# A change to a kernel

A Trainium2 kernel in Tile. Each change is traced through the code before it is run; then its result is given, and at the end why.

## The inputs

The reference program's inputs, by name, type and shape:

~~~text
x: float32 [2, 1024, 256]
ctx_1024: float32 [2, 77, 256]
L0_xattn_ln1_w: float32 [256]
L0_xattn_ln1_b: float32 [256]
L0_xattn_ln2_w: float32 [256]
L0_xattn_ln2_b: float32 [256]
L0_xattn_Wq: float32 [256, 1024]
L0_xattn_Wkv: float32 [256, 2048]
L0_xattn_Wo: float32 [1024, 256]
L0_ffn_Wr: float32 [8, 256]
L0_ffn_br: float32 [8]
L0_ffn_W1: float32 [8, 1024, 256]
L0_ffn_b1: float32 [8, 1024]
L0_ffn_W2: float32 [8, 256, 1024]
L0_ffn_b2: float32 [8, 256]
L0_ffn_gamma: float32 [256]
L0_ffn_beta: float32 [256]
L1_xattn_Wq: float32 [256, 256]
L1_xattn_bq: float32 [256]
L1_xattn_Wk: float32 [256, 256]
L1_xattn_bk: float32 [256]
L1_xattn_Wv: float32 [256, 256]
L1_xattn_bv: float32 [256]
L1_xattn_Wo: float32 [256, 256]
L1_xattn_bo: float32 [256]
L1_ffn_Wr: float32 [256, 8]
L1_ffn_router_bias: float32 [8]
L1_ffn_Wg: float32 [4, 256, 128]
L1_ffn_Wu: float32 [4, 256, 128]
L1_ffn_Wd: float32 [4, 128, 256]
L1_ffn_conv_w: float32 [4, 1, 256]
L1_ffn_conv_b: float32 [256]
~~~

## The kernel

This version passes the check below. Parts that the changes do not touch are left out, as marked.

~~~python
from contextlib import ExitStack
import concourse.bass as bass
import concourse.tile as tile
from concourse import mybir
from concourse.masks import make_identity
from concourse._compat import with_exitstack
F32 = mybir.dt.float32
I32 = mybir.dt.int32
AF = mybir.ActivationFunctionType
ALU = mybir.AluOpType
AX = mybir.AxisListType
PSUM = bass.MemoryType.PSUM
ORDERED = {mybir.EngineType.PE, mybir.EngineType.DVE, mybir.EngineType.Activation, mybir.EngineType.Pool}
P = 128
B, S, D = 2, 1024, 256
C = 77
NT = B * S // P
NBLK = 4
EPS = 1e-5
NEG = -1e30
H0, DH0 = 16, 64
NKEY = S + C
NKT = 9
KB = NKEY // 3
E0, F0 = 8, 1024
NF = F0 // P
TB = 256
# ... lines 28 to 31 left out
H1, DH1 = 16, 16
E1, EM, I1, KC = 8, 4, 128, 4
@with_exitstack
def tile_two_layers(ctx: ExitStack, tc: tile.TileContext, a: dict, out: bass.AP):
# ... lines 36 to 38 left out
    const = ctx.enter_context(tc.tile_pool(name="const", bufs=1))
    small = ctx.enter_context(tc.tile_pool(name="small", bufs=4))
    kvp = ctx.enter_context(tc.tile_pool(name="kv", bufs=1))
    lnp = ctx.enter_context(tc.tile_pool(name="ln", bufs=1))
    rp = ctx.enter_context(tc.tile_pool(name="route", bufs=2))
    ps_t = ctx.enter_context(tc.tile_pool(name="ps_t", bufs=3, space=PSUM))
    xr = const.tile([P, NT, D], F32, tag="xr", name="xr")
    for blk in range(NBLK):
        nc.sync.dma_start(out=xr[:, 4 * blk : 4 * blk + 4, :], in_=x_v[:, 4 * blk : 4 * blk + 4, :])
    ctx_sb = const.tile([C, B, D], F32, tag="ctx", name="ctx_sb")
    nc.scalar.dma_start(out=ctx_sb, in_=a["ctx_1024"].rearrange("b s d -> s b d"))
    ident = const.tile([P, P], F32, tag="ident", name="ident")
# ... lines 51 to 53 left out
    def mat(pool, name, shape, tag, src=None, q=None):
        t = pool.tile(shape, F32, tag=tag, name=tag)
        (q or nc.scalar).dma_start(out=t, in_=a[name] if src is None else src)
        return t
    def rows(pool, name, n, tag, q=None):
        return mat(pool, name, [P, n], tag, a[name].partition_broadcast(P), q)
# ... lines 60 to 77 left out
    def evac(dst, src, scale=None, to=None):
        if to is None:
            turn[0] += 1
            to = nc.scalar if turn[0] % 2 else nc.vector
        if to is nc.scalar:
            if scale is None:
                nc.scalar.copy(dst, src)
            else:
                nc.scalar.activation(dst, src, AF.Copy, scale=scale)
        elif scale is None:
            nc.vector.tensor_copy(dst, src)
        else:
            nc.vector.tensor_scalar_mul(dst, src, scale)
    def ln_measure(srcs, twice=False):
        n, rows = len(srcs), srcs[0].shape[0]
        st = small.tile([P, 4, 6], F32, tag="st", name="st")
        mv = small.tile([P, 4, 2], F32, tag="mv", name="mv")
        for i, s in enumerate(srcs):
            nc.vector.bn_stats(st[:rows, i, :], s)
            nc.vector.bn_aggr(mv[:rows, i, :], st[:rows, i, :])
        ve = small.tile([P, 4], F32, tag="ve", name="ve")
        if twice:
            nc.vector.tensor_scalar(ve[:rows, :n], mv[:rows, :n, 1], 1.0 + EPS, EPS * EPS, ALU.mult, ALU.add)
        else:
            nc.vector.tensor_scalar_add(ve[:rows, :n], mv[:rows, :n, 1], EPS)
        return mv, ve, rows, n
    def ln_power(measured):
        mv, ve, rows, n = measured
        rstd = small.tile([P, 4], F32, tag="rstd", name="rstd")
        nc.gpsimd.tensor_tensor(rstd[:rows, :n], ve[:rows, :n], neghalf[:rows, :n], ALU.pow)
        return mv, rstd
    def ln_stats(srcs, twice=False):
        return ln_power(ln_measure(srcs, twice))
    def ln_apply(dsts, srcs, stats):
        rows = srcs[0].shape[0]
        mv, rstd = stats
# ... lines 114 to 117 left out
    def layernorm(dsts, srcs):
        ln_apply(dsts, srcs, ln_stats(srcs))
# ... lines 120 to 154 left out
    w1a = {
        nm: mat(const, f"L1_xattn_W{nm}", [P, 2, D], "l1w" + nm, a[f"L1_xattn_W{nm}"].rearrange("(c p) d -> p c d", p=P))
        for nm in "kv"
# ... lines 158 to 161 left out
    tok = {}
    wts = const.tile([P, NT, 2], F32, tag="wts", name="wts")
# ... lines 164 to 188 left out
    def route(blk):
        b = blk // 2
        tiles = [4 * blk + i for i in range(4)]
        src = [xr[:, t, :] for t in tiles]
        st = {}
# ... lines 194 to 197 left out
        def values():
            if b not in tok:
                t = kvp.tile([P, 2, NKEY], F32, tag=f"kvT{b}", name=f"tok{b}")
                tok[b] = t.rearrange("p c s -> p (c s)")[:, : 8 * D].rearrange("p (t d) -> p t d", d=D)
            st["t"] = [tok[b][:, t % 8, :] for t in tiles]
            ln_apply(st["t"], src, st["s"])
        def turns():
            st["tT"] = rp.tile([P, 2, 512], F32, tag="tT", name="tT", bufs=1)
            for c in range(2):
                pt = ps_t.tile([P, 512], F32, tag="t", name="pt")
                for i in range(4):
                    nc.tensor.transpose(pt[:, i * P : (i + 1) * P], st["t"][i][:, c * P : (c + 1) * P], ident)
                evac(st["tT"][:, c, :], pt)
# ... lines 211 to 265 left out
        def weigh():
            ex = rp.tile([P, 4, E0], F32, tag="ex", name="ex")
            nc.vector.tensor_tensor(ex, st["lg"], st["m1"].unsqueeze(2).to_broadcast([P, 4, E0]), ALU.subtract)
            nc.scalar.activation(ex, ex, AF.Exp)
            nc.vector.tensor_tensor(ex, ex, st["sel"], ALU.mult)
            sm = rp.tile([P, 4], F32, tag="sm", name="sm")
            nc.vector.tensor_reduce(sm, ex, AX.X, ALU.add)
            nc.vector.reciprocal(sm, sm)
            rw = st["rw"] = rp.tile([P, 4, E0], F32, tag="rw", name="rw")
            nc.vector.tensor_tensor(rw, ex, sm.unsqueeze(2).to_broadcast([P, 4, E0]), ALU.mult)
            tmp = rp.tile([P, 4, E0], F32, tag="tmp", name="tmp")
            for k in range(2):
                nc.vector.tensor_tensor(tmp, rw, st["oh"][k], ALU.mult)
                nc.vector.tensor_reduce(wts[:, 4 * blk : 4 * blk + 4, k], tmp, AX.X, ALU.add)
        def bias():
            pt = ps_t.tile([P, 512], F32, tag="t", name="pt")
# ... lines 282 to 285 left out
            for i2 in range(0, 4, 2):
# ... lines 287 to 296 left out
                dst = tok[b][:, t0 : t0 + 2, :].rearrange("p n d -> p (n d)")
                nc.vector.tensor_tensor(dst, dst, pb, ALU.add)
        class R:
            pass
        for f in (measure, stats, values, turns, choose, place, scatter, weigh, bias):
            setattr(R, f.__name__, staticmethod(f))
        return R
    side = {}
    def side_context():
        ctxT = side["ctxT"] = lnp.tile([P, 2, B, C], F32, tag="ctxT", name="ctxT")
        for b in range(B):
            pt = ps_t.tile([P, 512], F32, tag="t", name="pt")
            for c in range(2):
                nc.tensor.transpose(pt[:, c * C : (c + 1) * C], ctx_sb[:, b, c * P : (c + 1) * P], ident[:C, :C])
            evac(ctxT[:, :, b, :], pt[:, : 2 * C].rearrange("p (c s) -> p c s", c=2))
    def side_keys():
        kT = side["kT"] = lnp.tile([P, 2, B * C], F32, tag="kT1", name="kT1")
        ps = ps_t.tile([P, 512], F32, tag="t", name="pk")
        for c in range(2):
            for ci in range(2):
                nc.tensor.matmul(
                    ps[:, c * B * C : (c + 1) * B * C],
                    w1a["k"][:, ci, c * P : (c + 1) * P],
                    side["ctxT"][:, ci, :, :].rearrange("p b s -> p (b s)"),
                    start=(ci == 0),
                    stop=(ci == 1),
                )
        for c in range(2):
            nc.scalar.activation(
                kT[:, c, :], ps[:, c * B * C : (c + 1) * B * C], AF.Identity, bias=bk1[:, c : c + 1]
            )
    def side_values():
        v1 = side["v1"] = lnp.tile([C, B, D], F32, tag="ch", name="v1")
        ps = ps_t.tile([P, 512], F32, tag="t", name="pv")
        for b in range(B):
            for ci in range(2):
                nc.tensor.matmul(
                    ps[:C, b * D : (b + 1) * D],
                    side["ctxT"][:, ci, b, :],
                    w1a["v"][:, ci, :],
                    start=(ci == 0),
                    stop=(ci == 1),
                )
        nc.vector.tensor_tensor(
            v1, ps[:C, :].rearrange("p (b d) -> p b d", b=B), bv1[:C].unsqueeze(1).to_broadcast([C, B, D]), ALU.add
        )
    def side_spread():
        hm = lnp.tile([P, 4], F32, tag="hm", name="hm")
        nc.vector.tensor_reduce(hm, ident.rearrange("p (r j k) -> p j r k", r=2, j=4), AX.XY, ALU.add)
        kbd = lnp.tile([P, 16 * C], F32, tag="xh", name="kbd")
        kbd = kbd.rearrange("p (c b j s) -> p c b j s", c=2, b=B, j=4)
        for j in range(4):
            nc.gpsimd.tensor_scalar_mul(
                kbd[:, :, :, j, :],
                side["kT"].rearrange("p c (b s) -> p c b s", b=B),
                hm[:, j : j + 1],
            )
        causal = lnp.tile([P, C], F32, tag="causal", name="causal")
        nc.gpsimd.memset(causal, 0.0)
        nc.gpsimd.affine_select(
            out=causal,
            in_=causal,
            compare_op=ALU.is_ge,
            fill=NEG,
            base=0,
# ... lines 362 to 368 stand in the diff
        wp = st.enter_context(tc.tile_pool(name="a_w", bufs=2))
        pj = st.enter_context(tc.tile_pool(name="a_pj", bufs=2))
        pb = st.enter_context(tc.tile_pool(name="a_pb", bufs=2))
        ptp = st.enter_context(tc.tile_pool(name="a_pt", bufs=1))
        ps_s = st.enter_context(tc.tile_pool(name="a_ps_s", bufs=1, space=PSUM))
        ps_v = st.enter_context(tc.tile_pool(name="a_ps_v", bufs=1, space=PSUM))
        def load_group(G):
            g = G % NG
            w = {}
            for nm, src, c0 in (
                ("q", "L0_xattn_Wq", g * GC),
                ("k", "L0_xattn_Wkv", g * GC),
                ("v", "L0_xattn_Wkv", H0 * DH0 + g * GC),
            ):
                w[nm] = wp.tile([P, 2, GC], F32, tag="w" + nm, name=f"w{nm}_{G}")
                nc.sync.dma_start(out=w[nm], in_=a[src][:, c0 : c0 + GC].rearrange("(c p) f -> p c f", p=P))
            w["o"] = wp.tile([P, 2, D], F32, tag="wo", name=f"wo_{G}")
            nc.sync.dma_start(
                out=w["o"], in_=a["L0_xattn_Wo"][g * GC : (g + 1) * GC, :].rearrange("(c p) d -> p c d", p=P)
# ... lines 388 to 390 left out
        def latents(blk):
            b, off = blk // 2, (blk % 2) * 512
            src = [xr[:, 4 * blk + i, :] for i in range(4)]
            st = {}
            def measure():
                st["m"] = ln_measure(src, twice=True)
            def stats():
                st["s"] = ln_power(st["m"])
            def values():
                xh = lnp.tile([P, 16 * C], F32, tag="xh", name="xh")
                st["x"] = xh[:, : 4 * D].rearrange("p (i d) -> p i d", i=4)
                ln_apply([st["x"][:, i, :] for i in range(4)], src, st["s"])
            def turns():
                for c in range(2):
                    pt = ps_t.tile([P, 512], F32, tag="t", name="pt")
                    for i in range(4):
                        nc.tensor.transpose(pt[:, i * P : (i + 1) * P], st["x"][:, i, c * P : (c + 1) * P], ident)
                    dst = kvT[b][:, c, off : off + 512]
                    if c:
                        nc.scalar.activation(dst, pt, AF.Identity, bias=ln2b[:, c : c + 1], scale=ln2w[:, c : c + 1])
                    else:
                        nc.vector.tensor_scalar(dst, pt, ln2w[:, c : c + 1], ln2b[:, c : c + 1], ALU.mult, ALU.add)
            return measure, stats, values, turns
        def contexts():
            src = [ctx_sb[:, b, :] for b in range(B)]
            stats = ln_stats(src)
            ch = lnp.tile([C, B, D], F32, tag="ch", name="ch")
            yield
            ln_apply([ch[:, b, :] for b in range(B)], src, stats)
            for b in range(B):
                for c in range(2):
                    pt = ps_t.tile([P, 512], F32, tag="t", name="pt")
                    nc.tensor.transpose(pt[:, :C], ch[:, b, c * P : (c + 1) * P], ident[:C, :C])
                    nc.vector.tensor_scalar(
                        kvT[b][:, c, S:NKEY], pt[:, :C], ln1w[:, c : c + 1], ln1b[:, c : c + 1], ALU.mult, ALU.add
# ... lines 426 to 429 left out
        def v_part(G, k2):
# ... lines 431 to 434 left out
            ps = ps_t.tile([P, 512], F32, tag="t", name="pv")
# ... lines 436 to 448 left out
        QK = (("q", 0, 512), ("k", 0, 512), ("k", 512, 1024), ("k", 1024, NKEY), ("q", 512, 1024))
        def qk_part(pair, n):
# ... lines 451 to 454 left out
                    pj.tile([P, S], F32, tag="qT", name="qT"),
                    pj.tile([P, NKEY], F32, tag="kT", name="kT"),
                )
            nm, n0, n1 = QK[n]
            dst = qk_of[pair][nm == "k"]
            ps = ps_t.tile([P, 512], F32, tag="t", name="pqk")
# ... lines 461 to 469 left out
        def out_part(G, t2):
            b = G // NG
            oT, wo = oT_of[G], groups[G]["o"]
            ps = ps_t.tile([P, 512], F32, tag="t", name="py")
# ... lines 474 to 482 left out
            dst = xr[:, b * 8 + t2 : b * 8 + t2 + 2, :].rearrange("p n d -> p (n d)")
# ... lines 484 to 486 left out
        def begin(u):
# ... lines 488 to 492 left out
            U.nm = pb.tile([P, 2, 8], F32, tag="nm", name="nm")
# ... lines 494 to 496 left out
        def context_scores(U):
# ... lines 498 to 508 left out
            for j in range(2):
                src = sbs[j][:, : 4 * C].rearrange("p (t s) -> p t s", t=4)
                nb = U.nm[:, 1, 4 * j : 4 * j + 4]
# ... lines 512 to 519 left out
        def score(U, t):
            q0 = U.qb * 512 + t * P
            sc = [ps_s.tile([P, S], F32, tag=f"s{j}", name=f"sc{j}") for j in range(2)]
            for n in range(2):
                for j in range(2):
                    nc.tensor.matmul(
                        sc[j][:, n * 512 : (n + 1) * 512],
                        U.qT[j * DH0 : (j + 1) * DH0, q0 : q0 + P],
                        U.kT[j * DH0 : (j + 1) * DH0, n * 512 : (n + 1) * 512],
                        start=True,
                        stop=True,
                    )
            U.pa[t] = pp.tile([P, 2, S], F32, tag="pa", name="pa")
            for j in range(2):
                r = 4 * j + t
                nc.vector.tensor_reduce(U.nm[:, 0, r : r + 1], sc[j], AX.X, ALU.max, negate=True)
                nc.scalar.activation(
                    U.pa[t][:, j, :], sc[j], AF.Exp, bias=U.nm[:, 0, r : r + 1], accum_out=U.l[:, 0, r : r + 1]
                )
# ... lines 539 to 562 left out
        def turn_tile(U, t, k0):
            if t == 0 and k0 == 0:
                U.pT = [ptp.tile([P, NKT, 512], F32, tag=f"pT{j}", name=f"pT{j}") for j in range(2)]
            for j in range(2):
                ps = ps_t.tile([P, 512], F32, tag="t", name="ptr")
# ... lines 568 to 572 left out
                evac(
                    U.pT[j][:, k0 : k0 + 4, t * P : (t + 1) * P],
                    ps.rearrange("p (n q) -> p n q", n=4),
                    to=(nc.scalar, nc.vector)[j],
                )
        def turn_context(U):
            for j in range(2):
                ps = ps_t.tile([P, 512], F32, tag="t", name="ptr")
# ... lines 581 to 583 left out
        def attend(U, kts):
            G, p = U.pair // 2, U.pair % 2
            v = v_of[G]
            if kts[0] == 0:
                U.po = ps_v.tile([P, 512], F32, tag="o", name="po")
            for kt in kts:
                r = krows(kt)
                for j in range(2):
                    h0 = (2 * p + j) * DH0
                    nc.tensor.matmul(
                        U.po[j * DH0 : (j + 1) * DH0, :],
                        v[:r, kt, h0 : h0 + DH0],
                        U.pT[j][:r, kt, :],
                        start=(kt == 0),
                        stop=(kt == NKT - 1),
                    )
            if kts[-1] == NKT - 1:
                if p == 0 and U.qb == 0:
                    oT_of[G] = pj.tile([P, 2, S], F32, tag="oT", name=f"oT_{G}", bufs=1)
                evac(oT_of[G][:, p, U.qb * 512 : (U.qb + 1) * 512], U.po)
        NPAIR, NU = 2 * B * NG, 4 * B * NG
        routes = [route(blk) for blk in range(NBLK)]
        with tc.manual_schedule(engines=ORDERED):
            fill, late = {}, {}
# ... lines 608 to 636 left out
            for G in range(B * NG):
                items = [lambda G=G, k2=k2: v_part(G, k2) for k2 in range(0, NKT, 2)]
# ... lines 639 to 662 left out
            for n in range(NCLEAR):
                fill.setdefault((2 + n // 4, n % 4), []).append(lambda n=n: clear(n))
            prev = None
            for u in range(NU):
                U = begin(u)
                if u % 4 == 0 and u // 4 + 1 < B * NG:
                    groups[u // 4 + 1] = load_group(u // 4 + 1)
                for t in range(4):
                    if prev is not None and t > 0:
                        turn_tile(prev, t, 0)
                    score(U, t)
                    if prev is None and t == 0:
                        context_scores(U)
                    if prev is not None:
                        if t == 0:
                            context_scores(U)
                            if prev.before is not None:
                                attend(prev.before, range(3, NKT))
# ... lines 681 to 684 left out
                        if t == 3:
                            attend(prev, range(3))
                    if t == 1:
                        sums_context(U)
                    if t == 3:
                        join(U)
                        for it in late.pop(u, []):
                            it()
                        combine(U, u == NU - 1)
                        if prev is not None:
                            turn_context(prev)
                    for it in fill.pop((u, t), []):
                        it()
                    if prev is not None and t > 0:
# ... lines 699 to 701 left out
            assert not late and not fill, (late, fill)
            r, G = routes[2], B * NG - 1
            attend(prev.before, range(3, NKT))
# ... lines 705 to 711 left out
            turn_tile(prev, 1, 4)
            r.values()
            scale_context(prev)
            turn_tile(prev, 2, 0)
            turn_tile(prev, 2, 4)
            turn_context(prev)
            r.turns()
            turn_tile(prev, 3, 0)
            turn_tile(prev, 3, 4)
            r.choose()
            attend(prev, range(4))
            r.place()
            attend(prev, range(4, NKT))
            for i in range(2):
                r.scatter(i)
            out_part(G, 4)
            out_part(G, 6)
            routes[3].measure()
            routes[3].stats()
            for i in range(2, 4):
# ... lines 732 to 745 stand in the diff
    rb1 = rows(lw, "L1_ffn_router_bias", E1, "rb1")
    wg1 = mat(lw, "wg", [P, EM, 2, I1], "wg1", a["L1_ffn_Wg"].rearrange("e (c p) i -> p e c i", p=P))
    wu1 = mat(lw, "wu", [P, EM, 2, I1], "wu1", a["L1_ffn_Wu"].rearrange("e (c p) i -> p e c i", p=P))
# ... lines 749 to 755 stand in the diff
        ps_h = st.enter_context(tc.tile_pool(name="b_ps_h", bufs=3, space=PSUM, reuse_waits="tile"))
        ps_o = st.enter_context(tc.tile_pool(name="b_ps_o", bufs=2, space=PSUM, reuse_waits="tile"))
        def table():
            pn = ps_t.tile([P, 512], F32, tag="t", name="pn")
            nc.tensor.matmul(pn[:, :E0], ones, run[:, NBLK, 0, :], start=True, stop=True)
            n8 = rp.tile([1, E0], F32, tag="n8", name="n8")
            nc.vector.tensor_copy(n8, pn[:1, :E0])
            m8 = rp.tile([1, E0, NK], F32, tag="m8", name="m8")
            nc.vector.tensor_tensor(
                m8,
                n8.unsqueeze(2).to_broadcast([1, E0, NK]),
                kblk[:1].unsqueeze(1).to_broadcast([1, E0, NK]),
                ALU.is_gt,
            )
            more = rp.tile([1, E0], F32, tag="more", name="more")
            nc.vector.tensor_reduce(more, m8, AX.X, ALU.add)
            cum = rp.tile([1, E0], F32, tag="cum", name="cum")
            nc.vector.tensor_copy(cum, more)
            for e in range(1, E0):
                nc.vector.tensor_tensor(cum[:, e : e + 1], cum[:, e - 1 : e], more[:, e : e + 1], ALU.add)
            le = rp.tile([1, NX, E0], F32, tag="le", name="le")
            nc.vector.tensor_tensor(
                le,
                cum.unsqueeze(1).to_broadcast([1, NX, E0]),
                slot[:1].unsqueeze(2).to_broadcast([1, NX, E0]),
# ... lines 781 to 783 left out
            nc.vector.tensor_reduce(ex[:, 0, :], le, AX.X, ALU.add)
            nc.vector.tensor_tensor(le, le, more.unsqueeze(1).to_broadcast([1, NX, E0]), ALU.mult)
            off = rp.tile([1, NX], F32, tag="off", name="off")
            nc.vector.tensor_reduce(off, le, AX.X, ALU.add)
            nc.vector.tensor_tensor(off, slot[:1], off, ALU.subtract)
            used = rp.tile([1, NX], F32, tag="used", name="used")
            nc.vector.tensor_tensor(used, slot[:1], cum[:, E0 - 1 : E0].to_broadcast([1, NX]), ALU.is_lt)
            nc.vector.tensor_scalar(off, off, 1.0, float(TB), ALU.add, ALU.mult)
            nc.vector.tensor_tensor(off, off, used, ALU.mult)
            nc.vector.scalar_tensor_tensor(ex[:, 1, :], ex[:, 0, :], float(CAP), off, ALU.mult, ALU.add)
# ... lines 794 to 798 left out
        def fetch(s):
            if s < E0:
                e, r0 = s, s * CAP
                w1, w2 = experts.pop(s)
# ... lines 803 to 811 left out
            xs = xp.tile([P, TB // P, D], F32, tag="xs", name="xs")
            src = tab_x[r0 : r0 + TB, :] if s < E0 else tab_x[bass.ds(r0, TB), :]
            nc.sync.dma_start(out=xs, in_=src.rearrange("(n p) d -> p n d", p=P))
            pt = ps_t.tile([P, 512], F32, tag="t", name="px")
            for c in range(2):
                for n in range(TB // P):
                    nc.tensor.transpose(
                        pt[:, c * TB + n * P : c * TB + (n + 1) * P], xs[:, n, c * P : (c + 1) * P], ident
                    )
            xT = xp.tile([P, 2, TB], F32, tag="xT", name="xT")
            evac(xT.rearrange("p c q -> p (c q)"), pt)
            return w1, w2, bs, xT
        def up(w1, bs, xT):
            hT = hp.tile([P, NF, TB], F32, tag="hT", name="hT")
            for f2 in range(0, NF, 2):
                ps = ps_h.tile([P, 512], F32, tag="h", name="ph")
                for n in range(2):
                    f = f2 + n
                    for c in range(2):
                        nc.tensor.matmul(
                            ps[:, n * TB : (n + 1) * TB],
# ... lines 833 to 837 left out
                for n in range(2):
                    f = f2 + n
                    src = ps[:, n * TB : (n + 1) * TB]
                    if f2 % 4:
                        nc.scalar.activation(hT[:, f, :], src, AF.Relu, bias=bs[:, f : f + 1])
                    else:
                        nc.vector.tensor_scalar(hT[:, f, :], src, bs[:, f : f + 1], 0.0, ALU.add, ALU.max)
            return hT
        def down(s, w2, hT):
            ps = ps_o.tile([P, 512], F32, tag="o", name="po")
            for i in range(TB // P):
                for f in range(NF):
                    nc.tensor.matmul(
                        ps[:, i * D : (i + 1) * D],
                        hT[:, f, i * P : (i + 1) * P],
                        w2[:, f, :],
                        start=(f == 0),
                        stop=(f == NF - 1),
                    )
            y = yp.tile([P, TB // P, D], F32, tag="y", name="y")
            evac(y.rearrange("p n d -> p (n d)"), ps)
            r0 = where.pop(s)
            dst = tab_y[r0 : r0 + TB, :] if s < E0 else tab_y[bass.ds(r0, TB), :]
            nc.sync.dma_start(out=dst.rearrange("(n p) d -> p n d", p=P), in_=y)
        for blk in range(3, NBLK):
            r = routes[blk]
            r.choose()
            r.place()
# ... lines 866 to 872 stand in the diff
        nxt = fetch(0)
        prev = None
        for s in range(NSLOT):
            w1, w2, bs, xT = nxt
            hT = up(w1, bs, xT)
            if s + 2 < E0:
                experts[s + 2] = load_expert(s + 2)
            if s + 1 < NSLOT:
                nxt = fetch(s + 1)
            if prev is not None:
                down(*prev)
            prev = (s, w2, hT)
            if s % 2 == 0 and s // 2 < NBLK:
# ... lines 886 to 896 stand in the diff
                    out=y,
                    out_offset=None,
# ... lines 899 to 1021 stand in the diff
        rp = st.enter_context(tc.tile_pool(name="d_r", bufs=2, reuse_waits="tile"))
        ps_g = st.enter_context(tc.tile_pool(name="d_ps_g", bufs=2, space=PSUM, reuse_waits="tile"))
        ps_o = st.enter_context(tc.tile_pool(name="d_ps_o", bufs=1, space=PSUM, reuse_waits="tile"))
        dg = one.tile([P, 2, KC, P], F32, tag="dg", name="dg")
        for c in range(2):
            for k in range(KC):
                nc.vector.tensor_scalar_mul(dg[:, c, k, :], ident, cw1[:, c * KC + k : c * KC + k + 1])
        hT = []
        for b in range(B):
            t = one.tile([P, 2, KC - 1 + S], F32, tag=f"hT{b}", name=f"hT{b}")
            for c in range(2):
                nc.gpsimd.memset(t[:, c, : KC - 1], 0.0)
            hT.append(t)
        def prepare2(blk):
            b, off = blk // 2, KC - 1 + (blk % 2) * 512
            tiles = [4 * blk + i for i in range(4)]
            h = wk.tile([P, 4, D], F32, tag="h", name="h")
            layernorm([h[:, i, :] for i in range(4)], [xr[:, t, :] for t in tiles])
            for t in tiles:
                nc.gpsimd.tensor_tensor(xr[:, t, :], xr[:, t, :], cb1, ALU.add)
            for c in range(2):
                pt = ps_t.tile([P, 512], F32, tag="t", name="pt")
                for i in range(4):
                    nc.tensor.transpose(pt[:, i * P : (i + 1) * P], h[:, i, c * P : (c + 1) * P], ident)
                evac(hT[b][:, c, off : off + 512], pt)
            pl = ps_t.tile([P, 512], F32, tag="t", name="pl")
            for i in range(4):
                for c in range(2):
                    nc.tensor.matmul(
                        pl[:, i * E1 : (i + 1) * E1],
                        hT[b][:, c, off + i * P : off + (i + 1) * P],
# ... lines 1053 to 1059 left out
            nc.vector.tensor_tensor(sb, sg, rb1.unsqueeze(1).to_broadcast([P, 4, E1]), ALU.add)
# ... lines 1061 to 1063 left out
            nc.vector.tensor_tensor(sel, sel, sg, ALU.mult)
            sm = rp.tile([P, 4], F32, tag="sm", name="sm")
            nc.vector.tensor_reduce(sm, sel, AX.X, ALU.add)
            nc.vector.tensor_scalar_add(sm, sm, 1e-9)
            nc.vector.reciprocal(sm, sm)
            cw = rp.tile([P, 4, E1], F32, tag="cw", name="cw")
            nc.vector.tensor_tensor(cw, sel, sm.unsqueeze(2).to_broadcast([P, 4, E1]), ALU.mult)
            for i, t in enumerate(tiles):
                nc.vector.scalar_tensor_tensor(
                    xr[:, t, :], h[:, i, :], cw[:, i, EM : EM + 1], xr[:, t, :], ALU.mult, ALU.add
                )
                nc.vector.scalar_tensor_tensor(
                    xr[:, t, :], h[:, i, :], cw[:, i, EM + 2 : EM + 3], xr[:, t, :], ALU.mult, ALU.add
                )
                nc.vector.tensor_scalar(h[:, i, :], h[:, i, :], 0.0, cw[:, i, EM + 3 : EM + 4], ALU.max, ALU.mult)
                nc.gpsimd.tensor_tensor(xr[:, t, :], xr[:, t, :], h[:, i, :], ALU.add)
            return cw
        def mlp(blk):
            b, off = blk // 2, KC - 1 + (blk % 2) * 512
            hid = wk.tile([P, EM, 512], F32, tag="hid", name="hid")
            for e in range(EM):
                pg = ps_g.tile([P, 512], F32, tag="g", name="pg")
                pu = ps_g.tile([P, 512], F32, tag="u", name="pu")
                for w, ps in ((wg1, pg), (wu1, pu)):
# ... lines 1088 to 1091 left out
                sl = wk.tile([P, 512], F32, tag="sl", name="sl")
# ... lines 1093 to 1133 left out
        for blk in range(NBLK):
# ... lines 1135 to 1186 left out
~~~

## The check

Each version is built for the chip and then run in the instruction-level simulator with its race detector on. The run must end, and the outputs must be finite and agree with the reference within bounds. A version can fail by a data race, a semaphore race, a deadlock, NaN or inf, wrong values, a read of memory that it has not written, or a refusal by the build. The simulator fills memory that was never written with NaN and refuses most reads of bytes that still belong to an earlier tile. Tile gives a tile its slot at its first write; tiles of one tag take their slots in the order in which the code first writes them, while other ready work may be reordered; a deadlock over slots is found when the kernel is built.

## Change 1, to the kernel above

~~~diff
--- before.py
+++ after.py
@@ -362,7 +362,17 @@
             pattern=[[-1, C]],
             channel_multiplier=1,
         )
-        return kbd, side["v1"], causal
+        nc.gpsimd.tensor_scalar_mul(bq1, bq1, 0.25)
+        v1p = lw.tile([C, B, H1, 32], F32, tag="v1p", name="v1p")
+        nc.gpsimd.memset(v1p, 0.0)
+        nc.gpsimd.memset(v1p[:, :, :, DH1 : DH1 + 1], 1.0)
+        nc.gpsimd.tensor_copy(v1p[:, :, :, :DH1], side["v1"].rearrange("s b (h d) -> s b h d", h=H1))
+        spread = lw.tile([P, 4, 32], F32, tag="spread", name="spread")
+        for i in range(4):
+            nc.gpsimd.tensor_copy(
+                spread[:, i, :], ident[:, 32 * i + DH1 : 32 * i + DH1 + 1].to_broadcast([P, 32])
+            )
+        return kbd, v1p, spread.rearrange("p i m -> p (i m)"), causal
     NG, GC = 4, H0 * DH0 // 4
     with ExitStack() as st:
         pp = st.enter_context(tc.tile_pool(name="a_p", bufs=5))
@@ -732,14 +742,19 @@
                 r.scatter(i)
             routes[3].values()
             routes[3].turns()
-    fw = ctx.enter_context(tc.tile_pool(name="fw", bufs=2, reuse_waits="tile"))
+    moe = ExitStack()
+    fw = moe.enter_context(tc.tile_pool(name="fw", bufs=2, reuse_waits="tile"))
     experts = {e: load_expert(e) for e in range(2)}
-    lw = ctx.enter_context(tc.tile_pool(name="lw", bufs=1, reuse_waits="tile"))
+    lw = ctx.enter_context(tc.tile_pool(name="lw", bufs=1, side="right", reuse_waits="tile"))
     b1 = mat(lw, "L0_ffn_b1", [P, E0 * NF], "b1")
-    for nm in "qo":
-        w1a[nm] = mat(lw, f"L1_xattn_W{nm}", [P, 2, D], "l1w" + nm, a[f"L1_xattn_W{nm}"].rearrange("(c p) d -> p c d", p=P))
+    w1a["q"] = mat(lw, "L1_xattn_Wq", [P, 2, D], "l1wq", a["L1_xattn_Wq"].rearrange("(c p) d -> p c d", p=P))
+    woP = lw.tile([P, 4, D], F32, tag="woP", name="woP")
+    nc.gpsimd.memset(woP, 0.0)
+    wo_v = a["L1_xattn_Wo"].rearrange("(n i d) o -> i d n o", i=4, d=DH1)
+    for i in range(4):
+        nc.scalar.dma_start(out=woP[32 * i : 32 * i + DH1, :, :], in_=wo_v[i])
+    nc.scalar.dma_start(out=woP[DH1 : DH1 + 1, 0, :], in_=a["L1_xattn_bo"].unsqueeze(0))
     bq1 = mat(lw, "L1_xattn_bq", [P, 2], "bq1")
-    bo1 = rows(lw, "L1_xattn_bo", D, "bo1")
     gamma = rows(lw, "L0_ffn_gamma", D, "gamma")
     beta = rows(lw, "L0_ffn_beta", D, "beta")
     wr1 = mat(lw, "L1_ffn_Wr", [P, 2, E1], "wr1", a["L1_ffn_Wr"].rearrange("(c p) e -> p c e", p=P))
@@ -749,7 +764,7 @@
     wd1 = mat(lw, "wd", [P, EM, D], "wd1", a["L1_ffn_Wd"].rearrange("e i d -> i e d"))
     cw1 = mat(lw, "cw", [P, 2 * KC], "cw1", a["L1_ffn_conv_w"])
     cb1 = rows(lw, "L1_ffn_conv_b", D, "cb1")
-    with ExitStack() as st:
+    with moe as st:
         xp = st.enter_context(tc.tile_pool(name="b_x", bufs=3, reuse_waits="tile"))
         hp = st.enter_context(tc.tile_pool(name="b_h", bufs=2, reuse_waits="tile"))
         yp = st.enter_context(tc.tile_pool(name="b_y", bufs=2, reuse_waits="tile"))
@@ -866,7 +881,7 @@
             for i in range(4):
                 r.scatter(i)
         ei = table()
-        kbd, v1, causal = side_spread()
+        kbd, v1p, spread, causal = side_spread()
         for blk in range(2, NBLK):
             routes[blk].weigh()
             routes[blk].bias()
@@ -886,11 +901,14 @@
                 for t in range(4 * (s // 2), 4 * (s // 2) + 4):
                     nc.gpsimd.tensor_tensor(xr[:, t, :], xr[:, t, :], beta, ALU.add)
         down(*prev)
-    gp = ctx.enter_context(tc.tile_pool(name="b_g", bufs=4, reuse_waits="tile"))
-    def collect(blk):
-        tiles = [4 * blk + i for i in range(4)]
-        acc = [tok[t // 8][:, t % 8, :] for t in tiles]
-        for i, t in enumerate(tiles):
+    with ExitStack() as st:
+        gp = st.enter_context(tc.tile_pool(name="b_g", bufs=16, reuse_waits="tile"))
+        wk = st.enter_context(tc.tile_pool(name="c_wk", bufs=1, reuse_waits="tile"))
+        ps_s = st.enter_context(tc.tile_pool(name="c_ps_s", bufs=2, space=PSUM, reuse_waits="tile"))
+        ps_v = st.enter_context(tc.tile_pool(name="c_ps_v", bufs=1, space=PSUM, reuse_waits="tile"))
+        got, stat = {}, {}
+        def gather(t):
+            got[t] = []
             for k in range(2):
                 y = gp.tile([P, D], F32, tag="yt", name="yt")
                 nc.gpsimd.indirect_dma_start(
@@ -899,123 +917,234 @@
                     in_=tab_y[:, :],
                     in_offset=bass.IndirectOffsetOnAxis(ap=pos[:, t, k : k + 1], axis=0),
                 )
-                nc.vector.scalar_tensor_tensor(acc[i], y, wts[:, t, k : k + 1], acc[i], ALU.mult, ALU.add)
-        mv, rstd = ln_stats(acc)
-        for i, t in enumerate(tiles):
-            nc.vector.scalar_tensor_tensor(acc[i], acc[i], mv[:, i, 0:1], gamma, ALU.subtract, ALU.mult)
+                got[t].append(y)
+        def acc(t):
+            return tok[t // 8][:, t % 8, :]
+        def weigh(t):
+            for k, y in enumerate(got.pop(t)):
+                nc.vector.scalar_tensor_tensor(acc(t), y, wts[:, t, k : k + 1], acc(t), ALU.mult, ALU.add)
+        def measure0(ts):
+            stat[0, ts[0]] = ln_measure([acc(t) for t in ts])
+        def measure1(ts):
+            stat[1, ts[0]] = ln_measure([xr[:, t, :] for t in ts])
+        def power(n, ts):
+            stat[n, ts[0]] = ln_power(stat[n, ts[0]])
+        def apply0(ts):
+            mv, rstd = stat.pop((0, ts[0]))
+            for i, t in enumerate(ts):
+                nc.vector.scalar_tensor_tensor(acc(t), acc(t), mv[:, i, 0:1], gamma, ALU.subtract, ALU.mult)
+                nc.vector.scalar_tensor_tensor(
+                    xr[:, t, :], acc(t), rstd[:, i : i + 1], xr[:, t, :], ALU.mult, ALU.add
+                )
+        h_of, hT_of, qT_of, pr_of, pT_of, raw_of, aT_of = {}, {}, {}, {}, {}, {}, {}
+        def shift(ts):
+            mv, rstd = stat[1, ts[0]]
+            nb = small.tile([P, 4], F32, tag="nb", name="nb")
             nc.vector.scalar_tensor_tensor(
-                xr[:, t, :], acc[i], rstd[:, i : i + 1], xr[:, t, :], ALU.mult, ALU.add
+                nb[:, : len(ts)], mv[:, : len(ts), 0], -1.0, rstd[:, : len(ts)], ALU.mult, ALU.mult
             )
-    with ExitStack() as st:
-        wk = st.enter_context(tc.tile_pool(name="c_wk", bufs=2, reuse_waits="tile"))
-        ps_s = st.enter_context(tc.tile_pool(name="c_ps_s", bufs=2, space=PSUM, reuse_waits="tile"))
-        ps_v = st.enter_context(tc.tile_pool(name="c_ps_v", bufs=1, space=PSUM, reuse_waits="tile"))
-        def prepare1(blk):
-            tiles = [4 * blk + i for i in range(4)]
-            h = wk.tile([P, 4, D], F32, tag="h", name="h")
-            layernorm([h[:, i, :] for i in range(4)], [xr[:, t, :] for t in tiles])
-            for t in tiles:
-                nc.gpsimd.tensor_tensor(xr[:, t, :], xr[:, t, :], bo1, ALU.add)
-            hT = wk.tile([P, 2, 512], F32, tag="hT", name="hT")
+            stat[1, ts[0]] = nb, rstd
+        def values(ts):
+            nb, rstd = stat.pop((1, ts[0]))
+            blk = ts[0] // 4
+            if ts[0] % 4 == 0:
+                h_of[blk] = wk.tile([P, 4, D], F32, tag="h", name="h")
+            for i, t in enumerate(ts):
+                nc.scalar.activation(
+                    h_of[blk][:, t % 4, :],
+                    xr[:, t, :],
+                    AF.Identity,
+                    bias=nb[:, i : i + 1],
+                    scale=rstd[:, i : i + 1],
+                )
+        def turns(blk, i0=0, i1=4):
+            if i0 == 0:
+                hT_of[blk] = wk.tile([P, 2, 512], F32, tag="hT", name="hT")
             for c in range(2):
                 pt = ps_t.tile([P, 512], F32, tag="t", name="pt")
-                for i in range(4):
-                    nc.tensor.transpose(pt[:, i * P : (i + 1) * P], h[:, i, c * P : (c + 1) * P], ident)
-                evac(hT[:, c, :], pt)
-            qT = wk.tile([P, 2, 512], F32, tag="qT", name="qT")
-            for c in range(2):
-                ps = ps_t.tile([P, 512], F32, tag="t", name="pq")
-                for ci in range(2):
-                    nc.tensor.matmul(
-                        ps, w1a["q"][:, ci, c * P : (c + 1) * P], hT[:, ci, :], start=(ci == 0), stop=(ci == 1)
-                    )
-                nc.vector.tensor_scalar(qT[:, c, :], ps, bq1[:, c : c + 1], 0.25, ALU.add, ALU.mult)
-            return qT
-        def scores1(t, c, qT):
-            b, i = t // 8, t % 4
+                for i in range(i0, i1):
+                    nc.tensor.transpose(pt[:, i * P : (i + 1) * P], h_of[blk][:, i, c * P : (c + 1) * P], ident)
+                evac(
+                    hT_of[blk][:, c, i0 * P : i1 * P], pt[:, i0 * P : i1 * P], to=(nc.scalar, nc.vector)[c]
+                )
+        def query(blk, c, i0=0, i1=4):
+            if i0 == 0:
+                qT_of[blk, c] = wk.tile([P, 512], F32, tag=f"qT{c}", name=f"qT{c}")
+            ps = ps_t.tile([P, 512], F32, tag="t", name="pq")
+            sl = slice(i0 * P, i1 * P)
+            for ci in range(2):
+                nc.tensor.matmul(
+                    ps[:, sl],
+                    w1a["q"][:, ci, c * P : (c + 1) * P],
+                    hT_of[blk][:, ci, sl],
+                    start=(ci == 0),
+                    stop=(ci == 1),
+                )
+            nc.scalar.activation(qT_of[blk, c][:, sl], ps[:, sl], AF.Identity, bias=bq1[:, c : c + 1], scale=0.25)
+        def score(n):
+            blk, c, i = n // 8, n // 4 % 2, n % 4
+            t, b = 4 * blk + i, blk // 2
             sc = ps_s.tile([P, 2, 512], F32, tag="s", name="sc")
             for g in range(2):
                 nc.tensor.matmul(
                     sc[:, g, : 4 * C],
-                    qT[g * 64 : (g + 1) * 64, c, i * P : (i + 1) * P],
+                    qT_of[blk, c][g * 64 : (g + 1) * 64, i * P : (i + 1) * P],
                     kbd[g * 64 : (g + 1) * 64, c, b, :, :].rearrange("p j s -> p (j s)"),
                     start=True,
                     stop=True,
                 )
-            pr = wk.tile([P, 8, C], F32, tag="pr", name="pr", bufs=3)
+            pr = pr_of[n] = wk.tile([P, 8, C], F32, tag="pr", name="pr", bufs=3)
             mx = small.tile([P, 8], F32, tag="mx", name="mx")
-            src = [sc[:, g, : 4 * C].rearrange("p (j s) -> p j s", j=4) for g in range(2)]
+            src = sc[:, :, : 4 * C].rearrange("p g (j s) -> p g j s", j=4)
+            dst = pr.rearrange("p (g j) s -> p g j s", g=2)
             if t % 8 == 0:
                 for g in range(2):
-                    dst = pr[:, 4 * g : 4 * g + 4, :]
-                    nc.vector.tensor_tensor(dst, src[g], causal.unsqueeze(1).to_broadcast([P, 4, C]), ALU.add)
-                src = [pr[:, 4 * g : 4 * g + 4, :] for g in range(2)]
-            for g in range(2):
-                m = mx[:, 4 * g : 4 * g + 4]
-                nc.vector.tensor_reduce(m, src[g], AX.X, ALU.max)
-                nc.vector.tensor_tensor(
-                    pr[:, 4 * g : 4 * g + 4, :], src[g], m.unsqueeze(2).to_broadcast([P, 4, C]), ALU.subtract
-                )
+                    nc.vector.tensor_tensor(
+                        dst[:, g], src[:, g], causal.unsqueeze(1).to_broadcast([P, 4, C]), ALU.add
+                    )
+                src = dst
+            m = mx.rearrange("p (g j) -> p g j", g=2)
+            nc.vector.tensor_reduce(m, src, AX.X, ALU.max)
+            nc.vector.tensor_tensor(dst, src, m.unsqueeze(3).to_broadcast([P, 2, 4, C]), ALU.subtract)
             nc.scalar.activation(pr, pr, AF.Exp)
-            return pr
-        attn_of = {}
-        def attend1(t, c, pr):
-            b = t // 8
-            if c == 0:
-                attn_of[t] = (
-                    ps_v.tile([P, D], F32, tag="o", name="pav"),
-                    small.tile([P, 16], F32, tag="s16", name="s16"),
-                )
-            pav, s16 = attn_of[t]
-            nc.vector.tensor_reduce(s16[:, 8 * c : 8 * c + 8], pr, AX.X, ALU.add)
-            pT = wk.tile([C, 8, P], F32, tag="pT", name="pT")
+        def turn_slot(n):
+            blk, c, i = n // 8, n // 4 % 2, n % 4
+            if i == 0:
+                pT_of[blk, c] = wk.tile([C, 8, 512], F32, tag=f"pT{c}", name=f"pT{c}")
+            pr = pr_of.pop(n)
             for g in range(2):
                 ps = ps_t.tile([P, 512], F32, tag="t", name="ptr")
                 for j in range(4):
                     nc.tensor.transpose(ps[:C, j * P : (j + 1) * P], pr[:, 4 * g + j, :], ident)
-                nc.scalar.copy(pT[:, 4 * g : 4 * g + 4, :].rearrange("p j q -> p (j q)"), ps[:C, :])
-            for j in range(8):
-                h0 = (8 * c + j) * DH1
+                nc.scalar.copy(
+                    pT_of[blk, c][:, 4 * g : 4 * g + 4, i * P : (i + 1) * P],
+                    ps[:C, :].rearrange("p (j q) -> p j q", j=4),
+                )
+        def attend(blk, c, g):
+            o = ps_v.tile([P, 512], F32, tag="o", name="o")
+            for i in range(4):
                 nc.tensor.matmul(
-                    pav[:, h0 : h0 + DH1], pT[:, j, :], v1[:, b, h0 : h0 + DH1], start=True, stop=True
-                )
-            if c == 0:
-                return
-            nc.vector.reciprocal(s16, s16)
-            at = wk.tile([P, D], F32, tag="at", name="at")
-            nc.vector.tensor_tensor(
-                at.rearrange("p (h d) -> p h d", h=H1),
-                pav.rearrange("p (h d) -> p h d", h=H1),
-                s16.unsqueeze(2).to_broadcast([P, H1, DH1]),
-                ALU.mult,
-            )
-            pt = ps_t.tile([P, 512], F32, tag="t", name="pt")
-            for ci in range(2):
-                nc.tensor.transpose(pt[:, ci * P : (ci + 1) * P], at[:, ci * P : (ci + 1) * P], ident)
-            aT = wk.tile([P, 2 * P], F32, tag="aT", name="aT")
-            nc.scalar.copy(aT, pt[:, : 2 * P])
+                    o[32 * i : 32 * i + 32, :],
+                    v1p[:, blk // 2, 8 * c + 4 * g + i, :],
+                    pT_of[blk, c][:, 4 * g + i, :],
+                    start=True,
+                    stop=True,
+                )
+            raw = raw_of[blk, c, g] = wk.tile([P, 512], F32, tag="raw", name="raw", bufs=3)
+            nc.scalar.copy(raw, o)
+        def divide(blk, c, g):
+            ps = ps_t.tile([P, 512], F32, tag="t", name="bc")
+            raw = raw_of.pop((blk, c, g))
+            nc.tensor.matmul(ps, spread, raw, start=True, stop=True)
+            rc = wk.tile([P, 512], F32, tag="rc", name="rc", bufs=2)
+            nc.vector.reciprocal(rc, ps)
+            if c == 0 and g == 0:
+                aT_of[blk] = wk.tile([P, 4, 512], F32, tag="aT", name="aT", bufs=2)
+            nc.gpsimd.tensor_tensor(aT_of[blk][:, 2 * c + g, :], raw, rc, ALU.mult)
+        def project(blk, i):
+            t = 4 * blk + i
             py = ps_t.tile([P, 512], F32, tag="t", name="py")
-            for ci in range(2):
+            for n in range(4):
                 nc.tensor.matmul(
-                    py[:, :D], aT[:, ci * P : (ci + 1) * P], w1a["o"][:, ci, :], start=(ci == 0), stop=(ci == 1)
+                    py[:, :D], aT_of[blk][:, n, i * P : (i + 1) * P], woP[:, n, :], start=(n == 0), stop=(n == 3)
                 )
             nc.vector.tensor_tensor(xr[:, t, :], xr[:, t, :], py[:, :D], ALU.add)
-        collect(0)
-        prev = None
-        qT_of = {0: prepare1(0)}
-        for blk in range(NBLK):
-            if blk + 1 < NBLK:
-                collect(blk + 1)
+        with tc.manual_schedule(engines=ORDERED):
+            fill, after = {}, {}
+            def at(n, f, *args):
+                fill.setdefault(n, []).append((f, args))
+            def collected(ts, n):
+                for i, t in enumerate(ts):
+                    at(n + (i + 1) // 2, weigh, t)
+                at(n + 2, measure0, ts)
+                at(n + 2, power, 0, ts)
+                at(n + 3, apply0, ts)
+            def tiles(blk):
+                return tuple(range(4 * blk, 4 * blk + 4))
+            for blk in range(NBLK):
+                n = 8 * blk
+                p = blk - 1
+                if blk:
+                    at(n, attend, p, 0, 1)
+                    at(n, divide, p, 0, 0)
+                    at(n + 1, divide, p, 0, 1)
+                    after[n + 1] = (attend, (p, 1, 0))
+                    at(n + 2, attend, p, 1, 1)
+                    at(n + 2, divide, p, 1, 0)
+                    at(n + 3, divide, p, 1, 1)
+                    for i in range(4):
+                        at(n + 4 + i, project, p, i)
+                at(n + 3, query, blk, 1)
+                if blk + 1 < NBLK:
+                    at(n + 3, measure1, tiles(blk + 1))
+                    at(n + 3, power, 1, tiles(blk + 1))
+                    at(n + 4, shift, tiles(blk + 1))
+                    at(n + 4, values, tiles(blk + 1))
+                    at(n + 5, turns, blk + 1)
+                at(n + 6, attend, blk, 0, 0)
+                if blk + 1 < NBLK:
+                    at(n + 7, query, blk + 1, 0)
+            h0, h1 = (0, 1), (2, 3)
+            for t in range(4):
+                gather(t)
+            for t in h0:
+                weigh(t)
+            measure0(h0)
+            power(0, h0)
+            for t in h1:
+                weigh(t)
+            measure0(h1)
+            apply0(h0)
+            measure1(h0)
+            power(1, h0)
+            power(0, h1)
+            shift(h0)
+            values(h0)
+            apply0(h1)
+            measure1(h1)
+            power(1, h1)
+            for t in tiles(1):
+                gather(t)
+            turns(0, 0, 2)
+            query(0, 0, 0, 2)
+            at(0, shift, h1)
+            at(0, values, h1)
+            at(0, turns, 0, 2, 4)
+            at(1, query, 0, 0, 2, 4)
+            early = {}
+            for t in tiles(1):
+                early.setdefault(t % 4 // 2, []).append((weigh, (t,)))
+            early[1] += [(measure0, (tiles(1),)), (power, (0, tiles(1)))]
+            early[2] = [(apply0, (tiles(1),))]
+            for n, fs in early.items():
+                fill.setdefault(n, []).extend(fs)
+            for t in tiles(2):
+                at(t % 4, gather, t)
+            collected(tiles(2), 4)
+            for t in tiles(3):
+                at(8 + t % 4, gather, t)
+            collected(tiles(3), 12)
+            for n in range(8 * NBLK):
+                score(n)
+                for f, args in fill.pop(n, []):
+                    f(*args)
+                if n >= 2:
+                    turn_slot(n - 2)
+                if n in after:
+                    f, args = after.pop(n)
+                    f(*args)
+            p = NBLK - 1
+            attend(p, 0, 1)
+            turn_slot(8 * NBLK - 2)
+            divide(p, 0, 0)
+            turn_slot(8 * NBLK - 1)
+            divide(p, 0, 1)
+            for g in range(2):
+                attend(p, 1, g)
+                divide(p, 1, g)
             for i in range(4):
-                if i == 2 and blk + 1 < NBLK:
-                    qT_of[blk + 1] = prepare1(blk + 1)
-                for c in range(2):
-                    t = 4 * blk + i
-                    pr = scores1(t, c, qT_of[blk])
-                    if prev is not None:
-                        attend1(*prev)
-                    prev = (t, c, pr)
-        attend1(*prev)
+                project(p, i)
+            assert not fill, fill
     with ExitStack() as st:
         one = st.enter_context(tc.tile_pool(name="d_one", bufs=1, reuse_waits="tile"))
         wk = st.enter_context(tc.tile_pool(name="d_wk", bufs=2, reuse_waits="tile"))
~~~

### Trace

1. The hunks in order.
 - `side_spread`: `bq1` scaled in place on Pool. New lw tiles `v1p` [77,2,16,32] and `spread` [128,4,32]. The return tuple grows to four.
 - Pools: `fw` moves to the ExitStack `moe`, `lw` to `side="right"`. Wo becomes `woP` [128,4,256]; `bo1` goes.
 - `with moe as st`, and a four-way unpack.
 - Third stage rewritten: `b_g` 16 slots, `c_wk` bufs=1, PSUM `c_ps_s` 2 x 2 banks and `c_ps_v` 1 bank, small tags `st/mv/ve/rstd/nb/mx`, manual order on PE, DVE, ACT and Pool.

2. Names in `side_spread`. It uses `lw` and `bq1`, which are assigned below its definition. Its only printed call follows `ei = table()`, after both are bound. The caller unpacks `kbd, v1p, spread, causal`. Rebinding `score`, `attend`, `tiles`, `fill` and `p` at function level comes after the attention stage has used its own; `route` and `prepare2` have a local `tiles`. `turn`, which `evac` uses, is not rebound (`turns` is another name). Closed.

3. `v1p` bytes. The memset covers everything, column 16 becomes 1.0, and columns 0..15 come from `side["v1"]` viewed as (h d). Columns 17..31 stay 0. All are Pool writes on the same partitions 0..76, so each Q7 core rereads only its own partitions, and Tile tracks the overlaps. Size is 2*16*32*4 = 4096 B.

4. `woP`. The row index of Wo is n*64 + i*16 + d, and `wo_v[i]` has shape [16,4,256], as has `woP[32*i : 32*i + DH1, :, :]`. Row 32i+d, plane n therefore holds head 4n+i. `attend` puts head 8c+4g+i in partitions 32i.., and `divide` writes plane 2c+g, so the head is 4n+i there too. The bias row is partition 16, plane 0, untouched by the i=0 DMA (0..15). The DMAs follow the memset as tracked writes. Closed by the matching index.

5. Does the bias arrive exactly once? `o[32i+16]` is the sum of exponentials. `spread[p, 32i+m] = ident[p, 32i+16]`, so `ps[32i+m] = raw[32i+16]`, a positive sum in every row. Row 16 of plane 0 becomes sum * 1/sum = 1 and meets bo; the other rows 16 (mod 32) meet zeros. Rows 17..31 are 0 * finite. `raw` is fully written, since four matmuls with M=32 cover 128 partitions x 512. No NaN enters. The old early `xr += bo1` came after the layernorm read, so adding it in `project` gives the same result.

6. `attend` on PE: K=77, M=32, N=512, outputs at partitions 0, 32, 64, 96 of one bank. The Trainium skill on PSUM says `first_mm` clears a bank only on the quadrants written, and that different column tiles may share a bank. All four have the same row tile. The ACT copy waits on the matmuls, which complete in program order. Legal.

7. Scale and layernorm. `query` gives 0.25*ps + 0.25*bq, since `bq1` was scaled once; the old form was (ps+bq)*0.25. `shift` gives nb = -mean*rstd, and Identity gives rstd*x + nb. Equal to rounding.

8. `score` operands: `src` is [128,2,4,77] over two banks, `dst` the same over `pr`, `m` broadcast on the last axis. That is one PSUM tensor input and one SBUF input, with three free dimensions. In the causal case `src = dst` is in place in SBUF, element for element. The reduce writes [128,2,4] of `mx`. Masked tiles are still t%8==0; later rows are at least 128 > 77. Closed.

9. Order of the statistics. Before the loop: measure0(h0), power; measure0(h1), apply0(h0), measure1(h0), power(1,h0), power(0,h1), shift, values, apply0(h1), measure1(h1), power(1,h1). Trip 0 fill: shift(h1), values(h1), turns(0,2,4). Trip 1: query(0,0,2,4), weigh 6 and 7, measure0(tiles 1), power. Trip 2: apply0(tiles 1). Trip 3: measure1(tiles 1), power. Trip 4: shift, values; trip 5: turns; trip 7: query(1,0); score(8) follows. For tiles 2: weigh at 4, 5, 5, 6, apply at 7, measure1 at 11. For tiles 3: apply at 15, measure1 at 19. Every pop finds its key. score(2), the first to use query columns 256.., comes after trip 1's fill.

10. Could a slot cycle arise under fixed order?
 - `mv` and `rstd`: four allocations before the loop. The fifth is in trip 1; it needs the first, last read by apply0(h0). By the sixth, in trip 3, the second is free too: `mv` was read by apply0(h1), `rstd` by values(h0). Free.
 - `yt`: 16 slots hold tiles 0..7. gather(8) at trip 0 takes tile 0's two slots, already weighed. gather(12) at trip 8 takes tile 4's, weighed at trip 0.
 - `pr`, 3 slots: score(n) needs slot n-3, read by turn_slot(n-3) at trip n-1.
 - `pT0`: refilled at trip 8blk+2; last old reader attend(blk-1,0,1) at 8blk. Complete at 8blk+5, first read at 8blk+6.
 - `pT1`: last turn at 8blk+9, and the `after` entry runs after that turn in the same trip. Next refill at 8blk+14, last reader at 8blk+10.
 - `raw`, 3 slots: the fourth attend, at 8blk+10, needs the first, read by divide at 8blk+8.
 - `hT`: turns at 8blk+5 after query(blk,1) at +3. `qT0`: rewritten at +7 after scores to +3. `qT1`: rewritten at next +3 after scores to +7. `h`: rewritten at +4 after earlier turns.
 - `aT`: complete at next +3, read at +4..+7.
 Every dependence points back in program order, so no cycle.

11. The tail. Trip 31 does turn_slot(29); then 30 and 31 follow, before attend(3,1,0). attend(3,0,0) ran at trip 30, attend(3,0,1) in the tail. All four divides precede project. The highest fill key is 31, so `assert not fill` holds.

12. Space. PSUM: 3 + 4 + 1 = 8 banks, as before. `c_wk`: h 4096, hT 4096, qT 4096, pr 7392, pT 32768, raw 6144, rc 4096, aT 16384 = 79072 B, plus `b_g` 16384 B. `fw` is freed first, about 32 KiB if two experts of w1 and w2 (8 KiB each) are held. The lw tiles come to roughly 27 KiB, xr 16 KiB, kv 17 KiB. The full total cannot be formed, but the visible parts leave room under 208 KiB. In stage b, lw grows by only 5632 B.

13. Pool nesting. `fw` and the b pools leave in reverse order on one side, while `lw` lives on the other, which is what allows `fw` to go before `lw`. Whether the builder accepts `side="right"` rests on unprinted code.

14. Slots for gathered tiles rise from 4 to 16 over 8 software DMA processors. The Trainium skill on DMA warns that two DMAs in flight on one semaphore can satisfy each other's wait. Tile assigns these semaphores and no printed line places one by hand; this remains a residual risk without a demonstrated fault.

15. Engine legality. `divide` on Pool reads `raw` and `rc`, both SBUF; the PSUM read is on DVE (`reciprocal`). `values` and `query` use [P,1] SBUF bias, as existing activations do.

16. Weighing. No certain fault was found. The riskiest new access is attend(p,1,0) reading `pT1` in the trip that finishes it; it closes by `if n in after:` standing below `turn_slot(n - 2)`. The remaining doubts are the space total, `side="right"` and the many gathers. The forecast is a pass.

Verdict before the run: it passes the check (chance of passing: 82 in 100).

### Result

The version passed the check. It also gave the right result on a Trainium2 chip.

## Why change 1 passed

A near version read memory that it had not written, or went out of bounds:

~~~text
RuntimeError: Attempt to read data for sbuf tensor pT1_10868 (id: 841) accessed memory that's potentially conflicting with
  - hT_10303 (line 840, id: 754)
~~~

From that version to this one:

~~~diff
--- before.py
+++ after.py
@@ -1051,5 +1051,5 @@
             nc.vector.tensor_tensor(xr[:, t, :], xr[:, t, :], py[:, :D], ALU.add)
         with tc.manual_schedule(engines=ORDERED):
-            fill = {}
+            fill, after = {}, {}
             def at(n, f, *args):
                 fill.setdefault(n, []).append((f, args))
@@ -1068,6 +1068,6 @@
                     at(n, attend, p, 0, 1)
                     at(n, divide, p, 0, 0)
-                    at(n + 1, attend, p, 1, 0)
                     at(n + 1, divide, p, 0, 1)
+                    after[n + 1] = (attend, (p, 1, 0))
                     at(n + 2, attend, p, 1, 1)
                     at(n + 2, divide, p, 1, 0)
@@ -1131,4 +1131,7 @@
                 if n >= 2:
                     turn_slot(n - 2)
+                if n in after:
+                    f, args = after.pop(n)
+                    f(*args)
             p = NBLK - 1
             attend(p, 0, 1)
~~~

The place most easily broken is the read of `pT1` by `attend(p, 1, 0)`. The last quarter of that tile, columns 384 to 511, is written by `turn_slot` for slot i = 3. With p = 0 that is `turn_slot(7)`, which runs in trip 9 under `if n >= 2:` as `turn_slot(n - 2)`. The fills of a trip run before it.

The near version put `at(n + 1, attend, p, 1, 0)` in the fills of trip 9, so `attend` read all 512 columns when only `turn_slot(4)` to `turn_slot(6)` had written 0 to 383. The message fits: a read of `pT1` met bytes still belonging to `hT_10303`, likely the `hT` of the freed expert stage, because this was the first use of the `pT1` slot. Tile orders a read behind writes already traced; it cannot wait for one the code writes later. This rule comes from the message and the code order.

The passing version stores the call in `after[n + 1]` and runs it below `turn_slot(n - 2)`, so the quarter is written first. The other slices keep their order without it: `pT0` is complete in trip 8blk+5 and first read in 8blk+6, and the tail calls `turn_slot(8 * NBLK - 1)` before `attend(p, 1, g)`.

The trace in hindsight. Step 10 decided it: `pT1` is complete at 8blk+9 and the `after` entry runs after that turn in the same trip. Step 16 named this as the riskiest access with the right closing line. The sums recount: `c_wk` 79072 B, `lw` growth 5632 B, eight PSUM banks, and the trips for weigh, apply and measure.

Step 13 rested on an unprinted builder rule for `side="right"`, and step 12 on a total it could not form; the pass shows both were accepted. Step 14 left the many gathers as a doubt; the simulator pass and the right result on the chip show no fault there, for the runs made.

To carry over. When a loop runs queued work before its own pipelined producer step, find for each queued reader the trip in which the last slice of its tile is written, and check that the reader stands in a later trip or below that write within the same trip.
